# A change to a kernel

A Trainium2 kernel in raw Bass. Each change is traced through the code before it is run; then its result is given, and at the end why.

## The inputs

From the reference program:

~~~python
kernel_name = 'mk_prb_d1_jaxref_r4_5d60d1'
~~~

The reference program's inputs, by name, type and shape:

~~~text
L0_attn_x: float32 [2, 4096, 512]
L0_attn_W_to_kv: float32 [128, 512]
L0_attn_W_compress: float32 [64, 128]
L0_attn_ln_gamma: float32 [64]
L0_attn_ln_beta: float32 [64]
L0_attn_W_q_comp: float32 [64, 64]
L0_attn_W_kv_comp: float32 [128, 64]
L0_attn_W_comp2lat: float32 [128, 64]
L0_attn_W_out_res: float32 [512, 128]
L0_attn_b_out_res: float32 [512]
L0_ffn_router_w: float32 [16, 512]
L0_ffn_gate_w: float32 [16, 512, 256]
L0_ffn_up_w: float32 [16, 512, 256]
L0_ffn_down_w: float32 [16, 256, 512]
L0_ffn_shared_gate_w: float32 [512, 512]
L0_ffn_shared_up_w: float32 [512, 512]
L0_ffn_shared_down_w: float32 [512, 512]
~~~

## The kernel

This version passes the check below. Parts that the changes do not touch are left out, as marked.

~~~python
from contextlib import ExitStack
import math
import numpy as np
import concourse.bass as bass
from concourse import mybir
F32 = mybir.dt.float32
F32R = mybir.dt.float32r
BF16 = mybir.dt.bfloat16
I32 = mybir.dt.int32
ALU = mybir.AluOpType
ACT = mybir.ActivationFunctionType
AX = mybir.AxisListType
P = 128
B, T, D = 2, 4096, 512
N = B * T
E, FE, FS = 16, 256, 512
C = 64
LAT = 128
GT = 4
GROUP = GT * P
NG = N // GROUP
KD = D // P
FC = FS // P
RT = P
AHEAD = 4
NRT = 2 * N // RT + E
# ... lines 27 to 29 left out
LN_EPS = 1e-5
# ... lines 31 to 35 left out
CA = C + 1
def value(ap):
    return ap.bitcast(F32)
# ... lines 39 to 41 left out
        mm = pe.matmul(dst, w, m, start=(first and i == 0), stop=(last and i == len(terms) - 1))
    return mm
def after(eng, sem, value):
    if isinstance(value, int) and value <= 0:
        return
    eng.wait_ge(sem, value)
def hold(eng, gate):
    eng.sem_inc(gate, 1)
def build(nc, x, w_kv, w_compT, gamma, beta, w_qk, w_qk_swap, w_vT, w_c2l, w_outT, b_out, routerT,
# ... lines 51 to 59 left out
    with ExitStack() as ctx:
        keep = lambda name, shape, dt: ctx.enter_context(nc.sbuf_tensor(name, shape, dt))
        ident = keep("ident", [P, P], F32)
# ... lines 63 to 73 left out
def prepare(nc, x, w_kv, w_compT, gamma, beta, w_qk, w_qk_swap, w_vT, b_out, routerT, sh_gate, sh_up,
# ... lines 75 to 77 left out
    with ctx:
        sb = lambda name, shape, dt=F32: ctx.enter_context(nc.sbuf_tensor(name, shape, dt))
        ps = lambda name: ctx.enter_context(nc.psum_tensor(name, [P, 512], F32))
        sem = lambda name: ctx.enter_context(nc.semaphore(name))
# ... lines 82 to 93 left out
        x4 = [sb(f"x4_{i}", [P, GT, D]) for i in range(2)]
        xn4 = sb("xn4", [P, GT, D])
        xb4 = [sb(f"xb4_{i}", [P, GT, D]) for i in range(2)]
        xT = [[sb(f"xT_{i}{c}", [P, KD, GROUP], F32R) for c in "hl"] for i in range(2)]
        cs = [sb(f"cs_{i}", [P, 2, GROUP]) for i in range(2)]
# ... lines 99 to 119 left out
        HT = NRT // 2
        half = sb("half", [P, 2, E]); spot = sb("spot", [P, 4, 2]); spoti = sb("spoti", [P, 2], I32)
        listed = xn4[:, 0, :].bitcast(I32).rearrange("p (c a b) -> p c a b", a=P, b=2); listf = xn4[:, 1, 0:2 * P].rearrange("p (c a) -> p c a", a=P)
        tile_p = sb("tile_p", [P, 2])
        tb = [ps("tb0"), ps("tb1")]
        lb, nb = ps("lb"), ps("nb")
# ... lines 126 to 132 stand in the diff
        lT_ev, lback_done, wqk_ev, ch_hi = sem("lT_ev"), sem("lback_done"), sem("wqk_ev"), sem("ch_hi")
        cT_done, ch_done, pos_done, pos_ev = sem("cT_done"), sem("ch_done"), sem("pos_done"), sem("pos_ev")
        qkv_done, qk_done, v_done, slot_done = sem("qkv_done"), sem("qk_done"), sem("v_done"), sem("slot_done")
        f_done, sg_done, h_done = sem("f_done"), sem("sg_done"), sem("h_done")
        d_done, d_ev = sem("d_done"), sem("d_ev")
# ... lines 138 to 144 stand in the diff
        st_xn, hi_done, split_done, ht_done, hh_done = sem("st_xn"), sem("hi_done"), sem("split_done"), sem("ht_done"), sem("hh_done")
# ... lines 146 to 148 left out
        cleared, t_hi = sem("cleared"), sem("t_hi")
        loads = [(ident[:, :], ident_in), (ht[:, :], w_kv), (wcT[:, :], w_compT),
# ... lines 151 to 157 left out
        CONSTS = 16 * len(loads)
        staged = (x4[1][:, :, :], xb4[1][:, :, :], xb4[0][:, :, :])
        x_g = x.rearrange("(g j p) d -> g p j d", j=GT, p=P)
        base_g = base_d.rearrange("(g j p) d -> g p j d", j=GT, p=P)
        xn_g = xn_d.rearrange("(g j p) d -> g p j d", j=GT, p=P)
        rope_g = rope
        def pick_g(ap, n):
            return ap[n] if isinstance(n, int) else ap[bass.ds(n, 1)].rearrange("o p j d -> p (o j) d")
        def pick_e(ap, n):
            return ap[n] if isinstance(n, int) else ap[bass.ds(n, 1)].rearrange("o a b -> (o a) b")
        def run(eng, first, step):
            first()
# ... lines 170 to 178 stand in the diff
        def known(n, number):
            return isinstance(n, int) and n == number
        def times(n, q):
# ... lines 182 to 198 stand in the diff
                    sp.dma_start(dst, src.rearrange("(k p) f -> p k f", p=P)).then_inc(weights_in, 16)
                sp.wait_ge(setup, 1)
                for part in range(3):
# ... lines 202 to 207 stand in the diff
                ew_k = ew[:, 0:2 * 2 * FE].rearrange("p (k a f) -> p k a f", a=2, f=FE)
# ... lines 209 to 212 left out
            def store_ew(n, c):
                sp.wait_ge(ew_lo, 2 * n + c + 1)
                hold(sp, sp_gate)
                dst = ew_d[n] if isinstance(n, int) else ew_d[bass.ds(n, 1)].rearrange("o p a c f -> (o p) a c f")
                for a in range(2):
                    sp.dma_start(dst[:, a, c, :], value(ewp[a][:, :])).then_inc(ew_st, 16)
            def store_xn(n):
                sp.wait_ge(xn_done, n + 1)
                hold(sp, sp_gate)
# ... lines 222 to 237 stand in the diff
                    sp.dma_start(pick_g(base_g, s), xb4[1 - q][:, :, :]).then_inc(st_base[1 - q], 16)
            def store_qkv(n, q):
                sp.wait_ge(qk_done, n + 1)
                sp.wait_ge(v_done, n + 1)
                hold(sp, sp_gate)
                cols = slice(n * GROUP, (n + 1) * GROUP) if isinstance(n, int) else bass.ds(n * GROUP, GROUP)
                sp.dma_start(q_d[:, cols], qks[q][0:C, :]).then_inc(st_qkv[q], 16)
                sp.dma_start(k_d[:, cols], qks[q][C:2 * C, :]).then_inc(st_qkv[q], 16)
                vdst = v_d[n] if isinstance(n, int) else v_d[bass.ds(n, 1)].rearrange("o p c -> (o p) c")
                sp.dma_start(vdst, vs[q][:, :, :].rearrange("p j c -> p (j c)")).then_inc(st_qkv[q], 16)
            run(sp, first, step)
            for q in range(2):
                sp.wait_ge(st_qkv[q], 48 * NG // 2)
                sp.wait_ge(st_base[q], 16 * NG // 2)
# ... lines 252 to 254 left out
        def _(pe):
            def shared_gu(s, q, f):
# ... lines 257 to 261 left out
                if f == 0:
                    pe.wait_ge(t_ev, 4 * s + 4)
                    if known(s, 0):
                        pe.wait_ge(split_done, 3)
                g, u = gb[2 * (f % 2)], gb[2 * (f % 2) + 1]
                for dst, w in ((g, wgp), (u, wup)):
                    mm = parts(pe, dst[:, :], [([a[:, k, f * P:(f + 1) * P] for a in w], [a[:, k, :] for a in xT[q]])
                                               for k in range(KD)])
                mm.then_inc(f_done, 1)
            def shared_down(s, j, ks=(0, FC)):
                pe.wait_ge(h_done, 4 * s + ks[1])
                mm = parts(pe, gb[j][:, :], [([a[:, k, j * P:(j + 1) * P] for a in h], [a[:, k, :] for a in wdp])
# ... lines 274 to 287 stand in the diff
                if known(n, 0):
                    pe.wait_ge(wc_ev, 3)
                mm = parts(pe, lb[0:C + E, :], [([a[:, k, :] for a in wcrp], [a[:, k, :] for a in xT[q]]) for k in range(KD)])
                mm.then_inc(l_done, 1)
            def logits_back(n):
                pe.wait_ge(lT_ev, n + 1)
                after(pe, qk_done, n)
                for j in range(GT):
                    mm = pe.transpose(nb[:, j * (C + E):(j + 1) * (C + E)], lT[:, j * P:(j + 1) * P], ident[0:C + E, 0:C + E])
                mm.then_inc(lback_done, 1)
            def turn_c(n):
                pe.wait_ge(cn_done, n + 1)
                hold(pe, pe_gate)
                for j in range(GT):
                    mm = pe.transpose(nb[:, j * P:(j + 1) * P], cn[:, j, :, :].rearrange("p a c -> p (a c)"), ident[:, :])
                mm.then_inc(cT_done, 1)
            def positions(n):
# ... lines 305 to 309 left out
                for i in range(GT):
                    mm = pe.matmul(lb[:, GT * E:(GT + 1) * E], ones[:, :], mask[:, i, :], start=(i == 0), stop=(i == GT - 1))
                mm.then_inc(pos_done, 1)
            def qkv(n):
# ... lines 314 to 316 left out
                for i, dst in enumerate((nb, tb[0])):
                    pe.matmul(dst[:, :], wqkp[0][:, i, :], chs[:, :], start=True, stop=False)
                    mm = pe.matmul(dst[:, :], wqkp[1][:, i, :], chs[:, :], start=False, stop=True)
                mm.then_inc(qkv_done, 1)
            def turn_tiles():
                pe.wait_ge(idx_done, 1)
                for c in range(2):
                    mm = pe.transpose(lb[0:1, c * HT:(c + 1) * HT], spot[0:HT, 0, c:c + 1], ident[0:HT, 0:HT])
                mm.then_inc(te_done, 1)
            def turn_numbers():
                pe.wait_ge(lf_done, 1)
                for c in range(2):
                    pe.transpose(nb[:, c * HT:(c + 1) * HT], listf[0:HT, c, :], ident[0:HT, 0:HT])
                    mm = pe.transpose(nb[:, NRT + c * HT:NRT + (c + 1) * HT], listed[0:HT, c, :, 1].bitcast(F32), ident[0:HT, 0:HT])
                mm.then_inc(li_done, 1)
            def first():
                pe.wait_ge(consts, CONSTS)
# ... lines 334 to 354 stand in the diff
                    turn_numbers()
# ... lines 356 to 358 left out
                if s is not None:
                    shared_down(s, 0, (0, FC - 1))
# ... lines 361 to 371 stand in the diff
            def silu(s, f):
                t = 4 * s + f
                act.wait_ge(f_done, t + 1)
                after(act, ht_done, t - 1)
                act.activation(sg[f % 2][:, :], gb[2 * (f % 2)][:, :], ACT.Silu).then_inc(sg_done, 1)
            def hidden_high(s, f):
                act.wait_ge(ht_done, 4 * s + f + 1)
                if f == 0:
                    after(act, d_done, 4 * s)
                act.copy(h[0][:, f, :], ht[:, :]).then_inc(hh_done, 1)
            def expert_high(n, c):
                act.wait_ge(ew_in, 96 * n + 48 * c + 48)
# ... lines 384 to 390 stand in the diff
                act.copy(lT[:, :], lb[0:C + E, :]).then_inc(lT_ev, 1)
# ... lines 392 to 395 left out
            def weights_high():
# ... lines 397 to 447 stand in the diff
                for j in range(GT):
                    i = dve.tensor_scalar(xn4[:, j, :], x4[q][:, j, :], mvx[:, j, 0:1], rsx[:, j:j + 1],
                                          ALU.subtract, ALU.mult)
                i.then_inc(xn_done, 1)
# ... lines 452 to 462 stand in the diff
                i.then_inc(mvc_done, 1)
            def choose(n):
                rev = rt[:, 0:GT, :]
                lg = lc[:, :, C:C + E]
# ... lines 467 to 473 stand in the diff
                    linked(n, o + 2)
                    dve.tensor_tensor(pb[:, :, :], eq[:, :, :], rev, ALU.mult).then_inc(chain, 1)
                    linked(n, o + 3)
                    dve.tensor_reduce(pick[:, c, :], pb[:, :, :], AX.X, ALU.max).then_inc(chain, 1)
                    linked(n, o + 4)
                    dve.tensor_tensor(oh[:, c, :, :], rev, wide(pick[:, c, :]), ALU.is_equal).then_inc(chain, 1)
                    linked(n, o + 5)
# ... lines 481 to 487 stand in the diff
                after(dve, w_done, n - 1)
                dve.tensor_tensor(gap[q][:, :], top[:, 1, :], top[:, 0, :], ALU.subtract).then_inc(gap_done, 1)
            def normed(n):
                dve.wait_ge(rsc_done, n + 1)
                for j in range(GT):
                    i = dve.tensor_scalar(cn[:, j, :, :], lc[:, j, 0:C].unsqueeze(1).broadcast_to([P, 2, C]),
                                          mvc[:, j, 0:1], rsc[:, j:j + 1], ALU.subtract, ALU.mult)
                i.then_inc(cn_done, 1)
            def scaled(n):
# ... lines 497 to 518 stand in the diff
                dve.tensor_copy(slot[q][:, :, :], slotf[:, :, :]).then_inc(slot_done, 1)
# ... lines 520 to 525 stand in the diff
                dve.wait_ge(cn_done, n + 1)
                dve.tensor_copy(vs[q][:, :, 0:C - 1], cn[:, :, 0, 0:C - 1]).then_inc(v_done, 1)
                dve.wait_ge(rope_done, n + 1)
                dve.tensor_tensor(qks[q][:, :], t1[:, :], t2[:, :], ALU.add).then_inc(qk_done, 1)
            def hidden(s, f):
                t = 4 * s + f
                dve.wait_ge(sg_done, t + 1)
                after(dve, h_done, t)
                dve.tensor_tensor(ht[:, :], gb[2 * (f % 2) + 1][:, :], sg[f % 2][:, :], ALU.mult).then_inc(ht_done, 1)
# ... lines 535 to 548 stand in the diff
            def added(s, q, j):
                if j == 0:
                    dve.wait_ge(xb_done, s + 1)
                dve.wait_ge(d_done, 4 * s + j + 1)
                dve.tensor_tensor(xb4[q][:, j, :], gb[j][:, :], xb4[q][:, j, :], ALU.add).then_inc(d_ev, 1)
            def first():
                dve.memset(ones[:, :], 1.0)
                dve.memset(zeros, 0.0)
                for i, number in enumerate((-0.5, -1.0, math.e)):
# ... lines 558 to 563 stand in the diff
                dve.tensor_copy(carry[:, :], rt[:, GT, :])
                dve.wait_ge(wc_done, 1)
                dve.tensor_copy(wcr[:, :, 0:C], nb[:, 0:KD * C].rearrange("p (k c) -> p k c", k=KD)).then_inc(wc_ev, 1)
# ... lines 567 to 569 left out
                dve.tensor_tensor(wcrp[1][:, :, :], wcr[:, :, :], value(wcrp[0][:, :, :]), ALU.subtract).then_inc(wc_ev, 1)
                dve.wait_ge(wc_ev, 3)
# ... lines 572 to 577 stand in the diff
                    dve.tensor_tensor(low[:, :, :], src, value(high[:, :, :]), ALU.subtract).then_inc(split_done, 1)
                dve.wait_ge(split_done, 3)
            links = [NG * LINKS]
            def link(i):
                links[0] += 1
                i.then_inc(chain, 1)
                dve.wait_ge(chain, links[0])
            def count_tiles():
                dve.wait_ge(xb_done, NG)
# ... lines 587 to 598 left out
            def find_rows():
                slots = slots_all[:, :, :].rearrange("p t c -> p (t c)")
# ... lines 601 to 622 left out
            def table_of_tiles():
# ... lines 624 to 627 left out
                link(dve.tensor_scalar(cnt[:, 4, :], cnt[:, 3, :], 1.0, None, ALU.add))
# ... lines 629 to 631 left out
            def numbers_of_tiles():
                dve.wait_ge(li_done, 1)
# ... lines 634 to 666 stand in the diff
                    scaled(n)
                    state_low(n)
                if s is not None:
                    hidden_low(s, 3)
                if n is None:
# ... lines 672 to 707 stand in the diff
                after(pool, scattered[q], times(n, q) * 8)
                hold(pool, pool_gate)
                pool.tensor_tensor(odds[:, 0, :], powers[:, 2, :], gap[q][:, :], ALU.pow).then_inc(odds_chain, 1)
                pool.wait_ge(odds_chain, 3 * n + 1)
                hold(pool, pool_gate)
                pool.tensor_scalar(odds[:, 1, :], odds[:, 0, :], 1.0, None, ALU.add).then_inc(odds_chain, 1)
# ... lines 714 to 717 left out
            def first():
                pool.wait_ge(setup, 1)
                root(0, 0, mvx, rsx, mvx_done, rsx_done)
# ... lines 721 to 727 stand in the diff
                pool.wait_ge(cleared, 48)
                hold(pool, pool_gate)
                for j in range(GT):
# ... lines 731 to 743 stand in the diff
            pool.wait_ge(idx_done, 1)
# ... lines 745 to 749 left out
def routed(nc, ew_d, xn_d, rows_out, ident, table, upto_tiles, ids_all, w_tiles):
    with ExitStack() as ctx:
        sb = lambda name, shape, dt=F32: ctx.enter_context(nc.sbuf_tensor(name, shape, dt))
        ps = lambda name: ctx.enter_context(nc.psum_tensor(name, [P, 512], F32))
        sem = lambda name: ctx.enter_context(nc.semaphore(name))
# ... lines 755 to 763 left out
        tb, gu, hb, db = [[ps(f"e{n}{i}") for i in range(2)] for n in ("tb", "gu", "hb", "db")]
        w_in, w_ready = pair("w_in"), sem("w_ready")
        rows_in, stored = [sem(f"rows_in{i}") for i in range(AHEAD)], pair("rstored")
        t_done, t_hi, t_lo = sem("et_done"), sem("et_hi"), sem("et_lo")
# ... lines 768 to 770 left out
        sp_gate = sem("esp_gate")
# ... lines 772 to 774 left out
            def load(e, q, at):
                if at is not None:
                    done = sp.value_load(upto_tiles[0:1, at], min_val=1, max_val=NRT + 1)
                    sp.wait_ge(d_ev, done)
                    hold(sp, sp_gate)
                src = ew_d[e] if isinstance(e, int) else ew_d[bass.ds(e, 1)].rearrange("o p a c f -> (o p) a c f")
                for a in range(2):
                    for c in range(2):
                        sp.dma_start(value(w[:, 1 - q, a, c, :]), src[:, a, c, :]).then_inc(w_in[q], 16)
                sp.wait_ge(w_in[q], 32 * (e - q) + 64)
                sp.sem_inc(w_ready, 1)
# ... lines 786 to 799 left out
            def turn(t):
                pe.wait_ge(rows_in[t % AHEAD], 16 * (t // AHEAD) + 16)
                after(pe, t_lo, t - 1)
                for k in range(KD):
                    mm = pe.transpose(tb[t % 2][:, k * P:(k + 1) * P], rows[t % AHEAD][:, k * P:(k + 1) * P], ident[:, :])
                mm.then_inc(t_done, 1)
# ... lines 806 to 842 left out
            def turned(t):
                act.wait_ge(t_done, t + 1)
                after(act, gu_done, t - 1)
                act.copy(rT[t % 2][0][:, :, :], tb[t % 2][:, :].rearrange("p (k t) -> p k t", k=KD)).then_inc(t_hi, 1)
            def silu(t):
                act.wait_ge(gu_done, t + 1)
                after(act, h_done, t - 1)
                act.activation(sg[t % 2][:, :], gu[t % 2][:, 0:FE], ACT.Silu).then_inc(sg_done, 1)
# ... lines 851 to 880 left out
            def turned(t):
                dve.wait_ge(t_hi, t + 1)
                dve.tensor_tensor(rT[t % 2][1][:, :, :], tb[t % 2][:, :].rearrange("p (k t) -> p k t", k=KD),
                                  value(rT[t % 2][0][:, :, :]), ALU.subtract).then_inc(t_lo, 1)
            def hidden(t):
                dve.wait_ge(sg_done, t + 1)
                after(dve, hb_done, t - 1)
                dve.tensor_tensor(h[t % 2][:, :], gu[t % 2][:, FE:2 * FE], sg[t % 2][:, :], ALU.mult).then_inc(h_done, 1)
# ... lines 889 to 901 left out
            def gather(t):
                after(pool, t_done, t - AHEAD + 1)
                pool.indirect_dma_start(rows[t % AHEAD][:, :], None, xn_d[:, :],
                                        bass.IndirectOffsetOnAxis(ap=ids_all[:, t:t + 1], axis=0)).then_inc(rows_in[t % AHEAD], 16)
            for t in range(TILES):
                gather(t)
def attend(nc, w_kv, w_c2l, w_outT, tri_in, q_d, k_d, v_d, base_d, rows_out, out, ident, slots_all,
           w_vT, gamma, beta, fold_in):
    with ExitStack() as ctx:
        sb = lambda name, shape, dt=F32: ctx.enter_context(nc.sbuf_tensor(name, shape, dt))
        ps = lambda name: ctx.enter_context(nc.psum_tensor(name, [P, 512], F32))
        sem = lambda name: ctx.enter_context(nc.semaphore(name))
# ... lines 914 to 916 left out
        LAG, NB = 3, 4
# ... lines 918 to 939 left out
        sum_w, fold_ev, mo_done, mo_ev, chain = sem("sum_w"), sem("fold_ev"), sem("mo_done"), sem("mo_ev"), sem("a_chain")
        m_done, m_red, mc_done, mt_done, mrow = sem("m_done"), sem("m_red"), sem("mc_done"), sem("mt_done"), sem("mrow")
        s_done, e_done, sel_done, pv_done = sem("s_done"), sem("e_done"), sem("sel_done"), sem("pv_done")
        dve_low, pool_low, o_hi = sem("dve_low"), sem("pool_low"), sem("o_hi")
        o_ev, l_done, l_ev, p_done, p_ev = sem("o_ev"), sem("al_done"), sem("l_ev"), sem("p_done"), sem("p_ev")
        base_in, out_st = [[sem(f"{name}{i}") for i in range(NB)] for name in ("base_in", "out_st")]
        one_in, two_in = sem("one_in"), sem("two_in")
        base_g = base_d.rearrange("(g j p) d -> g p j d", j=GT, p=P)
        out_g = out.rearrange("b t d -> (b t) d").rearrange("(g j p) d -> g p j d", j=GT, p=P)
        CONSTS = 16 * 8
        units = [GT * (n % QB + 1) for n in range(NG)]
# ... lines 951 to 953 left out
        def low_there(eng, u):
            if u < 0:
                return
            if by_pool[u]:
                eng.wait_ge(pool_low, pool_before[u] + 1)
            else:
                eng.wait_ge(dve_low, u - pool_before[u] + 1)
        def make_low(eng, n, kb):
            u, d = first_unit[n] + kb, kb - GT * (n % QB)
            off = max(0, d) * P
            eng.wait_ge(e_done, u + 1)
            if d >= 0:
                eng.wait_ge(sel_done, GT * n + d + 1)
# ... lines 967 to 979 left out
        def _(sp):
            def load_base(n):
                after(sp, out_st[n % NB], 16 * (n // NB))
                sp.dma_start(base[n % NB][:, :, :], base_g[n]).then_inc(base_in[n % NB], 16)
            def store_out(n):
                sp.wait_ge(p_ev, GT * n + GT)
                sp.dma_start(out_g[n], base[n % NB][:, :, :]).then_inc(out_st[n % NB], 16)
# ... lines 987 to 998 left out
            for n in range(NB):
                load_base(n)
            for n in range(NG):
                if n + 2 < NG:
# ... lines 1003 to 1010 stand in the diff
        @block.tensor
        def _(pe):
            def max_scores(n, v):
# ... lines 1014 to 1020 left out
                mm = pe.matmul(mb[g % 2][:, 0:w], qh[n % 2][:, j * P:(j + 1) * P], khl[:, key:key + w],
                               start=True, stop=(c < m))
                if c == m:
                    mm = pe.matmul(mb[g % 2][:, w - P:w], identb[:, :], future[:, :], start=False, stop=True)
                mm.then_inc(m_done, 1)
            def turn_max(n):
                pe.wait_ge(mc_done, n + 1)
                after(pe, l_ev, n - 1)
                for j in range(GT):
                    mm = pe.matmul(nb[0:CA, j * P:(j + 1) * P], mcol[:, j, :], ident[:, :], start=True, stop=True)
# ... lines 1031 to 1135 left out
        def _(dve):
# ... lines 1137 to 1161 left out
            def output_low(n):
                dve.wait_ge(o_hi, n + 1)
                dve.tensor_tensor(oT[1][:, :], ob[:, :], value(oT[0][:, :]), ALU.subtract).then_inc(o_ev, 1)
            def combine(n, j):
                t = GT * n + j
                if j == 0:
                    dve.wait_ge(l_done, n + 1)
                    link(dve.reciprocal(lr[:, :], nb[:, 0:2 * GT]))
                    dve.sem_inc(l_ev, 1)
                    dve.wait_ge(two_in, 16 * GT * (n + 1))
                row = base[n % NB][:, j, :]
                dve.wait_ge(p_done, t + 1)
                dve.scalar_tensor_tensor(out=row, in0=pj[:, :], scalar=lr[:, 2 * j:2 * j + 1], in1=row,
                                         op0=ALU.mult, op1=ALU.add).then_inc(p_ev, 1)
            dve.memset(mcol[:, :, :], 0.0)
            for q in range(2):
                dve.memset(value(qlm[q][C:P, :]), 0.0)
            dve.memset(value(kh1[C:P, :]), 0.0).then_inc(a_ready, 1)
            dve.wait_ge(a_ready, 1)
            dve.memset(value(kh1[C:CA, :]), 1.0)
            dve.tensor_copy(last[:, :], ident[:, C - 1:C + 1])
            dve.tensor_copy(identb[:, :], ident[:, :])
            lows_of(0)
            dve.wait_ge(const_in, CONSTS)
            dve.tensor_copy(future[:, :], tri[:, 1, :]).then_inc(a_ready, 1)
            dve.tensor_tensor(wz, wz, wo, ALU.add).then_inc(sum_w, 1)
# ... lines 1188 to 1196 left out
            dve.tensor_tensor(mop[1][:, :], mo2, value(mop[0][:, :]), ALU.subtract).then_inc(mo_ev, 1)
# ... lines 1198 to 1214 left out
        def _(pool):
            def gather(n, c):
                if c == 0:
                    pool.wait_ge(base_in[n % NB], 16 * (n // NB) + 16)
                else:
                    pool.wait_ge(one_in, 16 * GT * (n + 1))
                for j in range(GT):
                    pool.indirect_dma_start(base[n % NB][:, j, :], None, rows_out[:, :],
                                            bass.IndirectOffsetOnAxis(ap=slots_all[:, GT * n + j, c:c + 1], axis=0),
# ... lines 1224 to 1230 stand in the diff
                for d in range(GT):
                    u = first_unit[n] + GT * (n % QB) + d
                    pool.wait_ge(e_done, u + 1)
                    for buf in (ex[u % NE], prp[u % NP][0]):
                        part = buf[:, d * P:(d + 1) * P]
# ... lines 1236 to 1243 stand in the diff
    angle = np.arange(T, dtype=f)[:, None] * inv[None, :]
# ... lines 1245 to 1263 left out
    return np.eye(P, dtype=f), tri, np.concatenate([rev, start], axis=1), upto, token, tile_p, fold
# ... lines 1265 to 1271 left out
    ident, tri, route, upto, token, tile_p, fold = shape_tables()
# ... lines 1273 to 1291 left out
~~~

## The check

Each version is built for the chip and then run in the instruction-level simulator with its race detector on. The run must end, and the outputs must be finite and agree with the reference within bounds. A version can fail by a data race, a semaphore race, a deadlock, NaN or inf, wrong values, a read of memory that it has not written, or a refusal by the build. The simulator fills memory that was never written with NaN and refuses most reads of bytes that still belong to an earlier tile. The race detector takes semaphore waits and drains, with what follows from them, as order. Queue order serves between TensorE's matmuls and transposes, except in the row-tile case below; on another engine it does not order a compute instruction's write after an earlier compute instruction's read, whatever the distance. It also counts as data races, when nothing orders them, two engines on one PSUM bank and 32-partition quadrant, reads included; two matmuls from different row tiles of one tiling mode into one bank and quadrant; and two Pool instructions in which different Q7 cores both read or both write the same 16 partitions, the cores being counted from each operand's start partition. A wait on an engine's compute instruction covers its earlier compute instructions. Most reads of SBUF or PSUM bytes last written under another tensor's name are refused, padding included.

## Change 1, to the kernel above

~~~diff
--- before.py
+++ after.py
@@ -126,7 +126,7 @@
         gb = [ps(f"gb{i}") for i in range(4)]
         consts, x_in = sem("consts"), [sem("x_in0"), sem("x_in1")]
         setup, wc_done, wc_ev = sem("setup"), sem("wc_done"), sem("wc_ev")
-        chain, pool_chain = sem("chain"), sem("pool_chain")
+        chain, root_chain = sem("chain"), [sem("root_chain0"), sem("root_chain1")]
         mvx_done, rsx_done, xn_done, xb_done = sem("mvx_done"), sem("rsx_done"), sem("xn_done"), sem("xb_done")
         mvc_done, rsc_done, cn_done = sem("mvc_done"), sem("rsc_done"), sem("cn_done")
         t_done, t_ev, l_done, mask_done = sem("t_done"), sem("t_ev"), sem("l_done"), sem("mask_done")
@@ -138,7 +138,7 @@
         scattered = [sem("scattered0"), sem("scattered1")]
         st_qkv = [sem("st_qkv0"), sem("st_qkv1")]
         st_base = [sem("st_base0"), sem("st_base1")]
-        rope_done = sem("rope_done")
+        rope_done, cs_in, x_chain = sem("rope_done"), [sem("cs_in0"), sem("cs_in1")], sem("x_chain")
         gap_done, odds_chain, w_done = sem("gap_done"), sem("odds_chain"), sem("w_done")
         sp_gate = sem("sp_gate")
         dve_gate, pe_gate, pool_gate = sem("dve_gate"), sem("pe_gate"), sem("pool_gate")
@@ -170,9 +170,11 @@
             step(None, 0, 0)
             step(0, 1, 1)
             step(1, 2, 0)
-            with eng.Fori(1, NG // 2 - 1) as i:
+            with eng.Fori(1, NG // 2 - 2) as i:
                 step(2 * i, 2 * i + 1, 1)
                 step(2 * i + 1, 2 * i + 2, 0)
+            step(NG - 4, NG - 3, 1)
+            step(NG - 3, NG - 2, 0)
             step(NG - 2, NG - 1, 1)
             step(NG - 1, None, 0)
         block = ctx.enter_context(nc.Block())
@@ -182,17 +184,19 @@
             return 8 * (n - q)
         @block.sync
         def _(sp):
-            def load(n, q):
+            def load_x(n, q):
                 if known(n, 1):
                     sp.wait_ge(split_done, 1)
                 after(sp, xn_done, n - 1)
                 after(sp, xb_done, n - 1)
+                hold(sp, sp_gate)
+                sp.dma_start(x4[q][:, :, :], pick_g(x_g, n)).then_inc(x_in[q], 16)
+            def load_cs(n, q):
                 after(sp, qk_done, n - 1)
                 hold(sp, sp_gate)
-                sp.dma_start(x4[q][:, :, :], pick_g(x_g, n)).then_inc(x_in[q], 16)
-                sp.dma_start(cs[q][:, :, :], pick_g(rope_g, n)).then_inc(x_in[q], 16)
+                sp.dma_start(cs[q][:, :, :], pick_g(rope_g, n)).then_inc(cs_in[q], 16)
             def first():
-                load(0, 0)
+                load_x(0, 0)
                 for dst, src in loads:
                     sp.dma_start(dst, src).then_inc(consts, 16)
                 for dst, src in zip(staged, (sh_gate, sh_up, sh_down)):
@@ -202,6 +206,8 @@
                     sp.dma_start(list_d.rearrange("(a p c) o -> a p (c o)", a=3, p=P)[part], zeros.bitcast(I32)).then_inc(cleared, 16)
                 store_xn(0)
                 load_ew(0, 0)
+                load_cs(0, 0)
+                load_x(1, 1)
             def load_ew(n, c):
                 after(sp, ew_lo, 2 * n + c)
                 hold(sp, sp_gate)
@@ -222,16 +228,19 @@
                 sp.dma_start(pick_g(xn_g, n), xn4[:, :, :]).then_inc(st_xn, 16)
             def step(s, n, q):
                 if n is not None:
-                    more = not (isinstance(n, int) and n == NG - 1)
+                    more = not known(n, NG - 1)
                     if more:
-                        load(n + 1, 1 - q)
+                        load_cs(n + 1, 1 - q)
                     store_ew(n, 0)
                     load_ew(n, 1)
-                    store_qkv(n, q)
+                    if more:
+                        store_xn(n + 1)
+                        if not known(n, NG - 2):
+                            load_x(n + 2, q)
                     store_ew(n, 1)
                     if more:
                         load_ew(n + 1, 0)
-                        store_xn(n + 1)
+                    store_qkv(n, q)
                 if s is not None:
                     sp.wait_ge(d_ev, 4 * s + 4)
                     hold(sp, sp_gate)
@@ -274,14 +283,16 @@
                                              for k in range(*ks)], first=(ks[0] == 0), last=(ks[1] == FC))
                 if ks[1] == FC:
                     mm.then_inc(d_done, 1)
-            def turn(n, q):
-                pe.wait_ge(xn_done, n + 1)
-                after(pe, qk_done, n)
-                for j in range(GT):
-                    after(pe, t_ev, 4 * n + j - 1)
-                    for k in range(KD):
-                        mm = pe.transpose(tb[j % 2][:, k * P:(k + 1) * P], xn4[:, j, k * P:(k + 1) * P], ident[:, :])
-                    mm.then_inc(t_done, 1)
+            def turn(n, j):
+                if j == 0:
+                    pe.wait_ge(xn_done, n + 1)
+                if j == 1:
+                    after(pe, rope_done, n)
+                if j > 1:
+                    pe.wait_ge(t_ev, 4 * n + j - 1)
+                for k in range(KD):
+                    mm = pe.transpose(tb[1 - j % 2][:, k * P:(k + 1) * P], xn4[:, j, k * P:(k + 1) * P], ident[:, :])
+                mm.then_inc(t_done, 1)
             def logits(n, q):
                 pe.wait_ge(t_ev, 4 * n + 4)
                 after(pe, pos_ev, n)
@@ -334,21 +345,21 @@
                 for k in range(KD):
                     mm = pe.matmul(nb[:, k * C:(k + 1) * C], ht[:, k * P:(k + 1) * P], wcT[:, :], start=True, stop=True)
                 mm.then_inc(wc_done, 1)
+                for j in range(GT):
+                    turn(0, j)
             def step(s, n, q):
                 if s is not None:
                     shared_gu(s, 1 - q, 0)
                 if n is not None:
-                    turn(n, q)
+                    logits(n, q)
                 if s is not None:
                     shared_gu(s, 1 - q, 1)
                 if n is not None:
-                    logits(n, q)
+                    logits_back(n)
                 if s is not None:
                     shared_gu(s, 1 - q, 2)
                 if n is None:
                     turn_tiles()
-                if n is not None:
-                    logits_back(n)
                 if s is not None:
                     shared_gu(s, 1 - q, 3)
                 if n is None:
@@ -361,11 +372,11 @@
                     shared_down(s, 1, (0, FC - 1))
                 if n is not None:
                     qkv(n)
-                if s is not None:
-                    shared_down(s, 0, (FC - 1, FC))
-                    shared_down(s, 1, (FC - 1, FC))
-                    shared_down(s, 2)
-                    shared_down(s, 3)
+                for j in range(GT):
+                    if s is not None:
+                        shared_down(s, j, (FC - 1, FC) if j < 2 else (0, FC))
+                    if n is not None and not known(n, NG - 1):
+                        turn(n + 1, j)
             run(pe, first, step)
         @block.scalar
         def _(act):
@@ -384,7 +395,8 @@
                 after(act, ew_st, 64 * n + 32 * c)
                 act.copy(ewp[0][:, :], ew[:, :]).then_inc(ew_hi, 1)
             def first():
-                pass
+                for j in range(GT):
+                    turned(0, 0, j)
             def logits_out(n):
                 act.wait_ge(l_done, n + 1)
                 after(act, lback_done, n)
@@ -397,51 +409,51 @@
                 act.wait_ge(weights_in, 48)
                 for (dst, _), src in zip((wgp, wup, wdp), staged):
                     act.copy(dst[:, :, :], src).then_inc(hi_done, 1)
+            def turned(n, q, j):
+                act.wait_ge(t_done, 4 * n + j + 1)
+                act.copy(xT[q][0][:, :, j * P:(j + 1) * P],
+                         tb[1 - j % 2][:, :].rearrange("p (k t) -> p k t", k=KD)).then_inc(t_hi, 1)
             def step(s, n, q):
                 if s is not None:
                     silu(s, 0)
-                if n is not None:
-                    for j in range(GT):
-                        act.wait_ge(t_done, 4 * n + j + 1)
-                        act.copy(xT[q][0][:, :, j * P:(j + 1) * P],
-                                 tb[j % 2][:, :].rearrange("p (k t) -> p k t", k=KD)).then_inc(t_hi, 1)
-                if s is not None:
                     hidden_high(s, 0)
-                if n is not None:
-                    if known(n, 0):
-                        weights_high()
-                    expert_high(n, 0)
-                if s is not None:
-                    silu(s, 1)
-                    hidden_high(s, 1)
+                if known(n, 0):
+                    weights_high()
                 if n is not None:
                     logits_out(n)
-                if s is not None:
-                    silu(s, 2)
-                    hidden_high(s, 2)
+                    expert_high(n, 0)
+                if s is not None:
+                    for f in range(1, FC - 1):
+                        silu(s, f)
+                        hidden_high(s, f)
+                if n is not None:
+                    expert_high(n, 1)
+                if s is not None:
                     silu(s, 3)
                 if n is not None:
                     state_high(n)
                 if s is not None:
                     hidden_high(s, 3)
-                if n is not None:
-                    expert_high(n, 1)
+                if n is not None and not known(n, NG - 1):
+                    for j in range(GT):
+                        turned(n + 1, 1 - q, j)
             run(act, first, step)
         @block.vector
         def _(dve):
-            LINKS = 18
+            LINKS = 17
             def linked(n, k):
                 dve.wait_ge(chain, n * LINKS + k)
-            def norm(n, q):
-                dve.wait_ge(x_in[q], times(n, q) * 2 + 32)
+            def norm_sums(n, q):
+                dve.wait_ge(x_in[q], times(n, q) + 16)
                 for j in range(GT):
                     i = dve.bn_stats(stx[:, j, :], x4[q][:, j, :])
-                i.then_inc(chain, 1)
-                linked(n, 1)
+                i.then_inc(x_chain, 1)
+                dve.wait_ge(x_chain, n + 1)
                 hold(dve, dve_gate)
                 for j in range(GT):
                     i = dve.bn_aggr(mvx[:, j, :], stx[:, j, :])
                 i.then_inc(mvx_done, 1)
+            def norm(n, q):
                 after(dve, st_xn, 16 * n)
                 after(dve, t_done, 4 * n)
                 dve.wait_ge(rsx_done, n + 1)
@@ -452,11 +464,11 @@
             def compressed(n):
                 dve.wait_ge(lback_done, n + 1)
                 dve.tensor_copy(lc[:, :, :], nb[:, 0:GT * (C + E)].rearrange("p (j c) -> p j c", j=GT)).then_inc(chain, 1)
-                linked(n, 2)
+                linked(n, 1)
                 for j in range(GT):
                     i = dve.bn_stats(stc[:, j, :], lc[:, j, 0:C])
                 i.then_inc(chain, 1)
-                linked(n, 3)
+                linked(n, 2)
                 hold(dve, dve_gate)
                 for j in range(GT):
                     i = dve.bn_aggr(mvc[:, j, :], stc[:, j, :])
@@ -467,7 +479,7 @@
                 wide = lambda ap: ap.unsqueeze(2).broadcast_to([P, GT, E])
                 for c in range(2):
                     src = lg if c == 0 else rest[:, :, :]
-                    o = 3 + 6 * c
+                    o = 2 + 6 * c
                     dve.tensor_reduce(top[:, c, :], src, AX.X, ALU.max).then_inc(chain, 1)
                     linked(n, o + 1)
                     dve.tensor_tensor(eq[:, :, :], src, wide(top[:, c, :]), ALU.is_equal).then_inc(chain, 1)
@@ -481,7 +493,7 @@
                     if c == 0:
                         dve.scalar_tensor_tensor(out=rest[:, :, :], in0=oh[:, 0, :, :], scalar=-BIG, in1=lg,
                                                  op0=ALU.mult, op1=ALU.add).then_inc(chain, 1)
-                        linked(n, 9)
+                        linked(n, 8)
             def mask_and_gap(n, q):
                 after(dve, pos_done, n)
                 dve.tensor_tensor(mask[:, :, :], oh[:, 0, :, :], oh[:, 1, :, :], ALU.add).then_inc(mask_done, 1)
@@ -497,22 +509,22 @@
                 dve.wait_ge(ch_hi, n + 1)
                 dve.tensor_scalar(chf[:, :], nb[:, :], gam[:, 0:1], bet[:, 0:1], ALU.mult, ALU.add).then_inc(chain, 1)
             def state_low(n):
-                linked(n, 15)
+                linked(n, 14)
                 dve.tensor_tensor(chs[C:P, :], chf[C:P, :], value(chs[C:P, :]), ALU.subtract).then_inc(ch_done, 1)
             def slots(n, q):
                 dve.wait_ge(pos_done, n + 1)
                 dve.tensor_tensor(pb[:, :, :], lb[:, 0:GT * E].rearrange("p (j e) -> p j e", e=E),
                                   carry[:, :].unsqueeze(1).broadcast_to([P, GT, E]), ALU.add).then_inc(chain, 1)
-                linked(n, 16)
+                linked(n, 15)
                 dve.tensor_tensor(carry[:, :], lb[:, GT * E:(GT + 1) * E], carry[:, :], ALU.add).then_inc(pos_ev, 1)
                 for c in range(2):
                     i = dve.tensor_tensor(pk[:, c, :, :], oh[:, c, :, :], pb[:, :, :], ALU.mult)
                 i.then_inc(chain, 1)
-                linked(n, 17)
+                linked(n, 16)
                 for c in range(2):
                     i = dve.tensor_reduce(slotf[:, :, c], pk[:, c, :, :], AX.X, ALU.add)
                 i.then_inc(chain, 1)
-                linked(n, 18)
+                linked(n, 17)
                 after(dve, scattered[q], times(n, q) * 8)
                 at = slice(n * GT, (n + 1) * GT) if isinstance(n, int) else bass.ds(n * GT, GT)
                 dve.tensor_copy(tok[q][:, :, :, 0], token[:, at].unsqueeze(2).broadcast_to([P, GT, 2]))
@@ -520,6 +532,7 @@
                 dve.tensor_copy(slots_all[:, at, :], slotf[:, :, :])
             def roped(n, q):
                 dve.wait_ge(qkv_done, n + 1)
+                dve.wait_ge(cs_in[q], times(n, q) + 16)
                 dve.tensor_tensor(t1[:, :], nb[:, :], cs[q][:, 0, :], ALU.mult)
                 dve.tensor_tensor(t2[:, :], tb[0][:, :], cs[q][:, 1, :], ALU.mult).then_inc(rope_done, 1)
                 after(dve, st_qkv[q], times(n, q) * 3)
@@ -535,14 +548,13 @@
             def hidden_low(s, f):
                 dve.wait_ge(hh_done, 4 * s + f + 1)
                 dve.tensor_tensor(h[1][:, f, :], ht[:, :], value(h[0][:, f, :]), ALU.subtract).then_inc(h_done, 1)
-            def turned_low(n, q):
-                if known(n, 1):
+            def turned_low(n, q, j):
+                if known(n, 1) and j == 0:
                     dve.wait_ge(cleared, 48)
-                for j in range(GT):
-                    dve.wait_ge(t_hi, 4 * n + j + 1)
-                    cols = slice(j * P, (j + 1) * P)
-                    dve.tensor_tensor(xT[q][1][:, :, cols], tb[j % 2][:, :].rearrange("p (k t) -> p k t", k=KD),
-                                      value(xT[q][0][:, :, cols]), ALU.subtract).then_inc(t_ev, 1)
+                dve.wait_ge(t_hi, 4 * n + j + 1)
+                cols = slice(j * P, (j + 1) * P)
+                dve.tensor_tensor(xT[q][1][:, :, cols], tb[1 - j % 2][:, :].rearrange("p (k t) -> p k t", k=KD),
+                                  value(xT[q][0][:, :, cols]), ALU.subtract).then_inc(t_ev, 1)
             def expert_low(n, c):
                 dve.wait_ge(ew_hi, 2 * n + c + 1)
                 dve.tensor_tensor(ewp[1][:, :], ew[:, :], value(ewp[0][:, :]), ALU.subtract).then_inc(ew_lo, 1)
@@ -558,6 +570,7 @@
                     dve.memset(powers[:, i, :], number)
                 dve.memset(vs[0][:, :, C - 1:C], 1.0)
                 dve.memset(vs[1][:, :, C - 1:C], 1.0).then_inc(setup, 1)
+                norm_sums(0, 0)
                 norm(0, 0)
                 dve.wait_ge(consts, CONSTS)
                 dve.tensor_copy(before[:, :], tri[:, 0, :])
@@ -572,6 +585,8 @@
                 dve.tensor_copy(wqkp[0][:, :, :], wqk[:, :, :]).then_inc(wqk_ev, 1)
                 dve.wait_ge(wqk_ev, 1)
                 dve.tensor_tensor(wqkp[1][:, :, :], wqk[:, :, :], value(wqkp[0][:, :, :]), ALU.subtract).then_inc(wqk_ev, 1)
+                for j in range(GT):
+                    turned_low(0, 0, j)
             def weights_low():
                 for i, ((high, low), src) in enumerate(zip((wgp, wup, wdp), staged)):
                     dve.wait_ge(hi_done, i + 1)
@@ -634,33 +649,38 @@
                 dve.tensor_copy(ids_all[:, :], nb[:, 0:NRT])
                 link(dve.tensor_copy(w_tiles[:, :], nb[:, NRT:2 * NRT]))
             def step(s, n, q):
+                more = n is not None and not known(n, NG - 1)
                 if s is not None:
                     hidden(s, 0)
-                if n is not None:
-                    turned_low(n, q)
-                if known(n, 0):
-                    weights_low()
-                if s is not None:
                     hidden_low(s, 0)
                 if n is None:
                     count_tiles()
                     find_spots()
-                if n is not None and not known(n, 0):
+                if known(n, 0):
+                    weights_low()
+                if more:
+                    norm_sums(n + 1, 1 - q)
+                if n is not None:
                     expert_low(n, 0)
+                if more:
+                    norm(n + 1, 1 - q)
                 if s is not None:
                     hidden(s, 1)
-                    hidden_low(s, 1)
-                    hidden(s, 2)
                 if n is not None:
                     compressed(n)
                 if s is not None:
+                    hidden_low(s, 1)
+                if n is not None:
+                    choose(n)
+                    mask_and_gap(n, q)
+                    normed(n)
+                if s is not None:
+                    hidden(s, 2)
                     hidden_low(s, 2)
                 if n is None:
                     table_of_tiles()
                 if n is not None:
-                    choose(n)
-                    mask_and_gap(n, q)
-                    normed(n)
+                    expert_low(n, 1)
                 if s is not None:
                     hidden(s, 3)
                 if n is not None:
@@ -672,36 +692,34 @@
                     numbers_of_tiles()
                     find_rows()
                 if n is not None:
-                    slots(n, q)
                     roped(n, q)
-                if s is not None:
-                    added(s, 1 - q, 0)
-                    added(s, 1 - q, 1)
-                if known(n, 0):
-                    expert_low(0, 0)
-                    norm(1, 1)
-                    expert_low(0, 1)
-                elif n is not None:
-                    expert_low(n, 1)
-                    if not known(n, NG - 1):
-                        norm(n + 1, 1 - q)
-                if s is not None:
-                    added(s, 1 - q, 2)
-                    added(s, 1 - q, 3)
+                for j in range(GT):
+                    if more:
+                        turned_low(n + 1, 1 - q, j)
+                    if s is not None:
+                        added(s, 1 - q, j)
+                    if j == 1 and n is not None:
+                        slots(n, q)
             run(dve, first, step)
         @block.gpsimd
         def _(pool):
             def root(n, per, mv, rs, waited, done):
                 pool.wait_ge(waited, n + 1)
                 hold(pool, pool_gate)
-                pool.tensor_scalar(rs[:, :], mv[:, :, 1], LN_EPS, None, ALU.add).then_inc(pool_chain, 1)
-                pool.wait_ge(pool_chain, 2 * n + 1 + per)
+                pool.tensor_scalar(rs[:, :], mv[:, :, 1], LN_EPS, None, ALU.add).then_inc(root_chain[per], 1)
+                pool.wait_ge(root_chain[per], n + 1)
                 pool.tensor_tensor(rs[:, :], rs[:, :], powers[:, 0, :], ALU.pow).then_inc(done, 1)
-            def biased(n, q):
-                after(pool, st_base[q], times(n, q))
-                for j in range(GT):
+            def biased(n, q, js):
+                if js[0] == 0:
+                    if known(n, 0):
+                        pool.wait_ge(consts, CONSTS)
+                        pool.wait_ge(split_done, 3)
+                    after(pool, st_base[q], times(n, q))
+                    hold(pool, pool_gate)
+                for j in range(*js):
                     i = pool.tensor_tensor(xb4[q][:, j, :], x4[q][:, j, :], bias[:, :], ALU.add)
-                i.then_inc(xb_done, 1)
+                if js[1] == GT:
+                    i.then_inc(xb_done, 1)
             def weighted(n, q):
                 first_w, second_w = (tok[q][:, :, c, 1].bitcast(F32) for c in range(2))
                 pool.wait_ge(gap_done, n + 1)
@@ -721,7 +739,11 @@
             def step(s, n, q):
                 if n is None:
                     return
+                if not known(n, NG - 1):
+                    root(n + 1, 0, mvx, rsx, mvx_done, rsx_done)
+                biased(n, q, (0, GT // 2))
                 root(n, 1, mvc, rsc, mvc_done, rsc_done)
+                biased(n, q, (GT // 2, GT))
                 weighted(n, q)
                 pool.wait_ge(slot_done, n + 1)
                 pool.wait_ge(w_done, n + 1)
@@ -731,13 +753,6 @@
                     for c in range(2):
                         pool.indirect_dma_start(list_d[:, :], bass.IndirectOffsetOnAxis(ap=slot[q][:, j, c:c + 1], axis=0),
                                                 tok[q][:, j, c, :], None).then_inc(scattered[q], 16)
-                if known(n, 0):
-                    pool.wait_ge(consts, CONSTS)
-                    pool.wait_ge(split_done, 3)
-                    biased(0, 0)
-                if not known(n, NG - 1):
-                    root(n + 1, 0, mvx, rsx, mvx_done, rsx_done)
-                    biased(n + 1, 1 - q)
             run(pool, first, step)
             for q in range(2):
                 pool.wait_ge(scattered[q], 128 * NG // 2)
@@ -1003,8 +1018,8 @@
                     load_block(n + 2)
                 if n:
                     store_out(n - 1)
-                    if n - 1 + NB < NG:
-                        load_base(n - 1 + NB)
+                if 2 <= n < NG - NB + 2:
+                    load_base(n - 2 + NB)
             store_out(NG - 1)
             for b in range(NB):
                 sp.wait_ge(out_st[b], 16 * NG // NB)
@@ -1224,7 +1239,8 @@
                                             compute_op=ALU.add).then_inc((one_in, two_in)[c], 16)
             gather(0, 0)
             for n in range(NG):
-                gather(n, 1)
+                if n + 1 < NG:
+                    gather(n + 1, 0)
                 for kb in range(units[n]):
                     if by_pool[first_unit[n] + kb]:
                         make_low(pool, n, kb)
@@ -1236,8 +1252,10 @@
                         i = pool.affine_select(out=part, in_=part, pattern=[[1, P]], compare_op=ALU.is_ge, fill=0.0,
                                                base=0, channel_multiplier=-1)
                     i.then_inc(sel_done, 1)
+                if n == 0:
+                    gather(0, 1)
                 if n + 1 < NG:
-                    gather(n + 1, 0)
+                    gather(n + 1, 1)
 def rope_tables():
     f = np.float32
     inv = f(1.0) / np.power(f(10000.0), np.arange(0, C, 2, dtype=f) / f(C)).astype(f)
~~~

### Trace

1. The hunks in order.
   - Semaphores: `pool_chain` becomes `root_chain[2]`; `cs_in[2]` and `x_chain` are new.
   - Driver: `Fori(1, NG // 2 - 2)` plus two peeled steps.
   - SP: `load` splits into `load_x` and `load_cs`; `store_xn`, `load_x` and `store_qkv` move.
   - PE: `turn(n, j)` runs one group ahead, with tb swapped to `tb[1 - j % 2]`.
   - ACT: `turned` moves to the end of the step; `expert_high` moves.
   - DVE: `LINKS` becomes 17, `norm_sums` is split off, `turned_low` runs per j, and `slots` follows `roped`.
   - Pool: `root(n+1)` comes first and `biased` runs in halves.
   - Attention: `load_base` and both gathers are shifted.

2. Driver, NG=16. The loop i=1..5 gives n=3..12, then (12,13), (13,14), (14,15), (15,None). Each n occurs once and parities hold. `load_x(n + 2, q)` runs for n=0..13, so groups 2..15 load; groups 0 and 1 load in `first`. Nothing is loaded twice.

3. Load counts. `times(n,q)+16` gives 16, 32, ... per parity, matching one increment per load. Can a later load meet an earlier wait? Load n+2 waits `xn_done` n+2-1 = n+1, after DVE's wait for group n. `cs_in` is likewise behind `qk_done` n+1. Both counts are unambiguous.

4. x4. `load_x(m)` waits `xn_done` and `xb_done` at m-1, covering norm(m-2) and biased(m-2). For m=1, `split_done` 1 covers the staged gate weights in x4[1]. Pool reads x4[n%2] having waited `mvx_done` n+1 for an earlier root, and DVE waited `x_in` before that. At n=15 that wait was root(15,0) in step 14.

5. Chain. compressed gives 1 and 2, choose 3..8 and 9..13, scaled 14, slots 15, 16, 17. This matches LINKS=17 and every `linked` number printed; `links = [NG * LINKS]` follows. `x_chain` reaches n+1. Each `root_chain[per]` counts one per group and waits n+1.

6. Same-engine reuse. Is mvx overwritten while norm(n) still reads it? bn_aggr(n+1) follows the `x_chain` wait on bn_stats(n+1), which covers the earlier norm(n). stx is freed by norm(n)'s wait on `rsx_done`. rsx is rewritten by Pool after `mvx_done` n+2, also behind norm(n). pb, oh, lc and slotf have the `linked(n,17)` wait or the next step's chain waits between uses.

7. tb banks. turn(n+1,0) writes tb[1], last read by turned_low(n,2); logits(n) has waited `t_ev` 4n+4. turn(n+1,1) writes tb[0], used by qkv(n), and waits `rope_done` n+1. j=2 waits 4(n+1)+1 and j=3 waits 4(n+1)+2, each one the release of its own bank. qkv(n) writes tb[0] after `t_ev` 4n+4. No bank conflict appears.

8. xT. turned(n+1) overwrites xT[1-q], which shared_gu(n-1) reads. ACT waits for `t_done` from a transpose placed after all four shared_gu; the Trainium skill says matmuls complete in program order. DVE follows through `t_hi`, and keeps the `cleared` wait at group 1.

9. lb and nb. logits(n+1) waits `pos_ev` n+1, incremented by the last lb read in slots(n). logits_back waits `qk_done` n. Some waits in positions and qkv are left out, but their order on PE is kept.

10. Cycles, step 0. SP load_x(1) waits `split_done` 1; DVE weights_low needs ACT weights_high, which needs turned(0), PE turn(0) and turned_low(0) in `first`. Then norm_sums(1), Pool root(1,0), norm(1) and turn(1) follow. No edge returns.

11. Cycles, middle step n=6, s=5. expert_low(6,0) needs expert_high after logits_out(6), then norm(7), hidden(5,1), compressed(6). ACT's hidden_high(5,1) waits for that hidden. Pool root(6,1) follows root(7,0) and half of biased, whose `st_base` comes from SP step 5. SP load_x(8) waits `xb_done` 7, reachable after compressed(6). PE turn(7,2) waits turned_low(7,0), before DVE's added(5,0). Last step: find_spots precedes turn_tiles. All dependencies point backwards.

12. xb4. biased(0) waits consts and `split_done` 3, covering both staged buffers; biased(n) waits for base store n-2. added waits `xb_done`. The halves are disjoint and `xb_done` rides on the second.

13. Attention loads. n=2..13 load groups 4..15; group n+2 waits for store n-2, issued one iteration earlier. Pool's gather(n+1,0) needs a base loaded at SP iteration n-1. No cycle.

14. Gathers. For n≥1, gather(n+1,1) waits `one_in` 64(n+2), exactly all issued. At n=0, gather(1,0) is issued before gather(0,1), which waits only 64 while 128 are issued. Can gather(1,0) fill that count? The Trainium skill's DMA page says two DMAs in flight on one semaphore can pass a wait early. Nothing printed orders gather(1,0) after completion of gather(0,0). This stays a real exposure on the chip.

15. Does the checker count it? In the version given as passing, combine(n) waits `two_in` 64(n+1), while Pool issues gather(n+1,1) after waits on `base_in`, `one_in`, `e_done` and `pv_done` only, none implying combine(n) or completion of gather(n,1). That is the same pattern on the same Pool queue. It indicates that increments from one Pool queue are attributed in order, under which 64 names gather(0,0) exactly. The evidence is indirect, so the suspicion is weakened, not removed.

16. Weighing. Group pipelining, chain numbers and buffers close. The riskiest new access is gather(0,1) accumulating into base[0] behind `pool.wait_ge(one_in, 16 * GT * (n + 1))` with gather(1,0) in flight. If it is counted, the first failure is a semaphore race. The forecast leans to a pass, with that risk substantial.

Verdict before the run: it passes the check (chance of passing: 62 in 100).

### Result

The version failed with a semaphore race.

~~~text
SemaphoreRace: Pool (I-33782) waits for semaphore $228 one_in >= 64, which can be met by Pool (I-33745) (incremented it to 16), Pool (I-33748) (incremented it to 32), Pool (I-33751) (incremented it to 48), Pool (I-33754) (incremented it to 64) and also by Pool (I-33758) (incremented it to 80), Pool (I-33761) (incremented it to 96), Pool (I-33764) (incremented it to 112), Pool (I-33767) (incremented it to 128): on hardware the wait may pass after either.
~~~

## Trying a fix

Step 14 found it: I-33782 is `gather(0, 1)`'s wait for 64; 16 to 64 come from `gather(0, 0)`, 80 to 128 from the early `gather(1, 0)`. Issuing `gather(0, 1)` before the loop orders those later, and also puts `gather(1, 1)`'s `two_in` increments behind its own.

~~~diff
--- before.py
+++ after.py
@@ -1239,4 +1239,5 @@
                                             compute_op=ALU.add).then_inc((one_in, two_in)[c], 16)
             gather(0, 0)
+            gather(0, 1)
             for n in range(NG):
                 if n + 1 < NG:
@@ -1253,6 +1254,4 @@
                                                base=0, channel_multiplier=-1)
                     i.then_inc(sel_done, 1)
-                if n == 0:
-                    gather(0, 1)
                 if n + 1 < NG:
                     gather(n + 1, 1)
~~~

Only 64 can now be outstanding at the first `one_in` wait, and every later wait counts all gathers issued so far. The gathers run (0,0), (0,1), (1,0), (1,1), the passing version's order, so `two_in` keeps its ordering. The early wait needs only prologue loads of `base`. The remaining risk is a hidden deadlock or race from `load_base` coming later, or a fault elsewhere in this large change. Chance of passing: 82 in 100.

The patched version passed the check.

The pass confirms that the new order leaves no race on `one_in` or `two_in` that the check finds; the patched version was not run on a chip. It cures the fault: `gather(1, 0)` is issued only after the wait for `gather(0, 0)`. It gives up that overlap and the placing of `gather(0, 1)` after group 0's selects. No run tested the `two_in` exposure of the failing version alone.

## Why change 1 failed

The deciding rule, for DMAs that share a counting semaphore: an increment that a wait did not count must be ordered after the wait or after the increments it counted. In the passing kernel `gather(n, 1)` waited out `gather(n, 0)` before `gather(n + 1, 0)` was issued. On a chip `gather(0, 1)` could accumulate into `base[0]` before `gather(0, 0)` landed, and the Trainium skill's DMA page says that a write landing inside another accumulate's read and write is lost.

The trace in hindsight. Step 14 had the exact pair, counts and rule; step 15 talked it away. It took the passing `two_in` waits for "the same pattern", inferred that one Pool queue's increments are attributed in order, and said that Pool's waits imply no completion of `gather(n,1)`.

The printed order shows otherwise. In the passing kernel `gather(n + 1, 0)` is issued after `gather(n, 1)`, and `gather(n + 1, 1)` waits for its full `one_in` count. By the same page, SWDGE posts from all 16 engines, and each increment lands only after that engine's earlier writes. That full count therefore covers `gather(n, 1)` before `two_in` rises again, which is the likely reason the checker accepted it.

At n = 0 of the changed code `gather(1, 0)` precedes `gather(0, 1)`, so `one_in` lost the order of its later increments after the wait, and `two_in` lost this cover; the patched version restores both. Step 13 looked at these gathers only for cycles, and no step counted `two_in` for the new order. Step 16 did rank step 14's race as the largest risk and named the semaphore race as the first failure; its fault was to lean to a pass on step 15's inference.

To carry over. When DMAs that share a counting semaphore are issued earlier, list at each wait every increment that can be issued before the wait passes, and ask of each one that it does not count whether it is ordered after the wait or after the increments that it counts. Before taking an accepted wait as a precedent, check whether a full wait on a later DMA of the same queue covers the earlier one.
